# Threshold of the semaphore wait that paces the Pool engine's indirect gathers into the ring

A Trainium2 kernel in raw Bass, reviewed for correctness before it was run.

## The reference

~~~python
import numpy as np
import jax
import jax.numpy as jnp
def _softmax(x, axis=-1):
    return jax.nn.softmax(x, axis=axis)
def _gelu(x):
    return jax.nn.gelu(x, approximate=True)
def _silu(x):
    return jax.nn.silu(x)
def _sigmoid(x):
    return jax.nn.sigmoid(x)
def _layernorm(x, axis=-1, eps=1e-05):
    m = jnp.mean(x, axis=axis, keepdims=True)
    v = jnp.var(x, axis=axis, keepdims=True)
    return (x - m) / jnp.sqrt(v + eps)
def _scatter_add(tgt, idx, src, axis=0):
    return tgt.at[idx].add(src)
def _segment_sum(src, seg, n):
    return jax.ops.segment_sum(src, seg, n)
kernel_name = 'mk_gps_d1_gnn_r32_65b0d6'
def setup_inputs(seed: int=0):
    np.random.seed(seed)
    _w = jnp.asarray
    def _rec_inputs():
        import jax
        import jax.numpy as jnp
        _gk = jax.random.key(seed)
        x = -0.0002117 + 1 * jax.random.normal(jax.random.fold_in(_gk, 1), (3125, 256), jnp.float32)
        _s = jax.random.randint(jax.random.fold_in(_gk, 2), (25000,), 0, 3125, jnp.int32)
        _d = jax.random.randint(jax.random.fold_in(_gk, 3), (25000,), 0, 3125, jnp.int32)
        _loop = jnp.arange(3125, dtype=jnp.int32)
        src = jnp.concatenate([_s, _d, _loop])
        dst = jnp.concatenate([_d, _s, _loop])
        _o = jnp.argsort(dst, stable=True)
        src = src[_o]
        dst = dst[_o]
        edge_weight = jax.random.uniform(jax.random.fold_in(_gk, 12), (53125,), jnp.float32, 0.0, 1)
        return (x, src, dst, edge_weight)
    x, src, dst, edge_weight = _rec_inputs()
    def _L0_gnn_setup():
        import jax, jax.numpy as jnp
        import numpy as np
        N_NODES = 3125
        N_EDGES = 100000
        D_IN = 256
        D_OUT = 256
        key = jax.random.key(seed)
        k1, k2, k3, k4, k5 = jax.random.split(key, 5)
        X = jax.random.normal(k1, (N_NODES, D_IN), dtype=jnp.float32)
        edge_row = jax.random.randint(k2, (N_EDGES,), 0, N_NODES, dtype=jnp.int32)
        edge_col = jax.random.randint(k3, (N_EDGES,), 0, N_NODES, dtype=jnp.int32)
        edge_val = jax.random.uniform(k4, (N_EDGES,), dtype=jnp.float32)
        W = jax.random.normal(k5, (D_OUT, D_IN), dtype=jnp.float32) * (6.0 / (D_IN + D_OUT)) ** 0.5
        b = jnp.zeros((D_OUT,), dtype=jnp.float32)
        return {'X': X, 'edge_row': edge_row, 'edge_col': edge_col, 'edge_val': edge_val, 'W': W, 'b': b}
    _L0_gnn_all = _L0_gnn_setup()
    _L0_gnn_in = {k: v for k, v in _L0_gnn_all.items() if k in ('W', 'b')}
    del _L0_gnn_all
    def _L0_mix_setup():
        import jax, jax.numpy as jnp
        import numpy as np
        N, F, C, H = (32, 128, 256, 8)
        D = C // H
        EPS_ATTN = 1e-06
        EPS_LN = 1e-05
        def layer_norm(x, g, b):
            mu = jnp.mean(x, axis=-1, keepdims=True)
            var = jnp.var(x, axis=-1, keepdims=True)
            return (x - mu) * jax.lax.rsqrt(var + EPS_LN) * g + b
        key = jax.random.key(seed)
        ks = jax.random.split(key, 8)
        s = 1.0 / np.sqrt(C)
        return {'x': jax.random.normal(ks[0], (N, F, C), jnp.float32), 'Wqkv': jax.random.uniform(ks[1], (3 * C, C), jnp.float32, -s, s), 'ln1_g': jnp.ones((C,), jnp.float32), 'ln1_b': jnp.zeros((C,), jnp.float32), 'W1': jax.random.uniform(ks[2], (C, C), jnp.float32, -s, s), 'b1': jax.random.uniform(ks[3], (C,), jnp.float32, -s, s), 'W2': jax.random.uniform(ks[4], (C, C), jnp.float32, -s, s), 'b2': jax.random.uniform(ks[5], (C,), jnp.float32, -s, s), 'ln2_g': jnp.ones((C,), jnp.float32), 'ln2_b': jnp.zeros((C,), jnp.float32)}
    _L0_mix_all = _L0_mix_setup()
    _L0_mix_in = {k: v for k, v in _L0_mix_all.items() if k in ('Wqkv', 'ln1_g', 'ln1_b', 'W1', 'b1', 'W2', 'b2', 'ln2_g', 'ln2_b')}
    del _L0_mix_all
    def _L0_ffn_setup():
        import math
        import jax, jax.numpy as jnp
        import numpy as np
        CAPACITY_FACTOR = 1.25
        TOP_K = 2
        LN_EPS = 1e-05
        def _layer_norm(x, gamma, beta):
            mu = jnp.mean(x, axis=-1, keepdims=True)
            var = jnp.var(x, axis=-1, keepdims=True)
            return (x - mu) * jax.lax.rsqrt(var + LN_EPS) * gamma + beta
        key = jax.random.key(seed)
        ks = jax.random.split(key, 4)
        B, S, D, F, E = (8, 128, 256, 512, 8)
        x = jax.random.normal(ks[0], (B, S, D), dtype=jnp.float32)
        Wr = jax.random.normal(ks[1], (D, E), dtype=jnp.float32) / np.sqrt(D)
        br = jnp.zeros((E,), jnp.float32)
        W1 = jax.random.normal(ks[2], (E, D, F), dtype=jnp.float32) / np.sqrt(D)
        b1 = jnp.zeros((E, F), jnp.float32)
        W2 = jax.random.normal(ks[3], (E, F, D), dtype=jnp.float32) / np.sqrt(F)
        b2 = jnp.zeros((E, D), jnp.float32)
        gamma = jnp.ones((D,), jnp.float32)
        beta = jnp.zeros((D,), jnp.float32)
        return {'x': x, 'Wr': Wr, 'br': br, 'W1': W1, 'b1': b1, 'W2': W2, 'b2': b2, 'gamma': gamma, 'beta': beta}
    _L0_ffn_all = _L0_ffn_setup()
    _L0_ffn_in = {k: v for k, v in _L0_ffn_all.items() if k in ('Wr', 'br', 'W1', 'b1', 'W2', 'b2', 'gamma', 'beta')}
    del _L0_ffn_all
    return {'x': x, 'src': src, 'dst': dst, 'edge_weight': edge_weight, 'L0_gnn_W': _L0_gnn_in['W'], 'L0_gnn_b': _L0_gnn_in['b'], 'L0_mix_Wqkv': _L0_mix_in['Wqkv'], 'L0_mix_ln1_g': _L0_mix_in['ln1_g'], 'L0_mix_ln1_b': _L0_mix_in['ln1_b'], 'L0_mix_W1': _L0_mix_in['W1'], 'L0_mix_b1': _L0_mix_in['b1'], 'L0_mix_W2': _L0_mix_in['W2'], 'L0_mix_b2': _L0_mix_in['b2'], 'L0_mix_ln2_g': _L0_mix_in['ln2_g'], 'L0_mix_ln2_b': _L0_mix_in['ln2_b'], 'L0_ffn_Wr': _L0_ffn_in['Wr'], 'L0_ffn_br': _L0_ffn_in['br'], 'L0_ffn_W1': _L0_ffn_in['W1'], 'L0_ffn_b1': _L0_ffn_in['b1'], 'L0_ffn_W2': _L0_ffn_in['W2'], 'L0_ffn_b2': _L0_ffn_in['b2'], 'L0_ffn_gamma': _L0_ffn_in['gamma'], 'L0_ffn_beta': _L0_ffn_in['beta']}
def reference(x, src, dst, edge_weight, L0_gnn_W, L0_gnn_b, L0_mix_Wqkv, L0_mix_ln1_g, L0_mix_ln1_b, L0_mix_W1, L0_mix_b1, L0_mix_W2, L0_mix_b2, L0_mix_ln2_g, L0_mix_ln2_b, L0_ffn_Wr, L0_ffn_br, L0_ffn_W1, L0_ffn_b1, L0_ffn_W2, L0_ffn_b2, L0_ffn_gamma, L0_ffn_beta):
    import jax
    import jax.numpy as jnp
    def _L0_gnn_ref(X, edge_row, edge_col, edge_val, W, b):
        import jax, jax.numpy as jnp
        import numpy as np
        N_NODES = 3125
        N_EDGES = 100000
        D_IN = 256
        D_OUT = 256
        msgs = edge_val[:, None] * X[edge_col]
        h = jax.ops.segment_sum(msgs, edge_row, num_segments=N_NODES)
        return h @ W.T + b
    def _L0_mix_ref(x, Wqkv, ln1_g, ln1_b, W1, b1, W2, b2, ln2_g, ln2_b):
        import jax, jax.numpy as jnp
        import numpy as np
        N, F, C, H = (32, 128, 256, 8)
        D = C // H
        EPS_ATTN = 1e-06
        EPS_LN = 1e-05
        def layer_norm(x, g, b):
            mu = jnp.mean(x, axis=-1, keepdims=True)
            var = jnp.var(x, axis=-1, keepdims=True)
            return (x - mu) * jax.lax.rsqrt(var + EPS_LN) * g + b
        n, f, c = x.shape
        qkv = jnp.einsum('nfc,oc->nfo', x, Wqkv)
        q, k, v = jnp.split(qkv, 3, axis=-1)
        q = q.reshape(n, f, H, D)
        k = k.reshape(n, f, H, D)
        v = v.reshape(n, f, H, D)
        q = jax.nn.elu(q) + 1.0
        k = jax.nn.elu(k) + 1.0
        kv = jnp.einsum('nshd,nshm->nhmd', k, v)
        ksum = jnp.sum(k, axis=1)
        z = 1.0 / (jnp.einsum('nlhd,nhd->nlh', q, ksum) + EPS_ATTN)
        t = jnp.einsum('nlhd,nhmd,nlh->nlhm', q, kv, z)
        t = t.reshape(n, f, c)
        x1 = layer_norm(t + x, ln1_g, ln1_b)
        h = jax.nn.gelu(jnp.einsum('nfc,oc->nfo', x1, W1) + b1, approximate=False)
        y = jnp.einsum('nfc,oc->nfo', h, W2) + b2
        return layer_norm(y + x1, ln2_g, ln2_b)
    def _L0_ffn_ref(x, Wr, br, W1, b1, W2, b2, gamma, beta):
        import math
        import jax, jax.numpy as jnp
        import numpy as np
        CAPACITY_FACTOR = 1.25
        TOP_K = 2
        LN_EPS = 1e-05
        def _layer_norm(x, gamma, beta):
            mu = jnp.mean(x, axis=-1, keepdims=True)
            var = jnp.var(x, axis=-1, keepdims=True)
            return (x - mu) * jax.lax.rsqrt(var + LN_EPS) * gamma + beta
        B, S, D = x.shape
        E = Wr.shape[1]
        N = B * S
        K = TOP_K
        logits = jnp.mean(x, axis=1) @ Wr + br
        routing_weights = jax.nn.softmax(logits, axis=-1)
        capacity = float(math.ceil(N * CAPACITY_FACTOR / E))
        expected_loads = routing_weights.sum(axis=0) * (N / B)
        scale = jnp.where(expected_loads > capacity, capacity / expected_loads, 1.0)
        routing_weights = jax.nn.softmax(routing_weights * scale, axis=-1)
        rw_tok = jnp.broadcast_to(routing_weights[:, None, :], (B, S, E)).reshape(N, E)
        top_w, top_i = jax.lax.top_k(rw_tok, K)
        top_w = jax.nn.softmax(top_w, axis=-1)
        xf = x.reshape(N, D)
        h = jax.nn.gelu(jnp.einsum('nd,edf->enf', xf, W1) + b1[:, None, :], approximate=False)
        y = jnp.einsum('enf,efd->end', h, W2) + b2[:, None, :]
        w_dense = jnp.zeros((N, E), x.dtype).at[jnp.arange(N)[:, None], top_i].add(top_w)
        out = jnp.einsum('ne,end->nd', w_dense, y).reshape(B, S, D)
        out = _layer_norm(out + x, gamma, beta)
        return out
    xn = _layernorm(x, axis=-1)
    x = x + _L0_gnn_ref(xn, src, dst, edge_weight, L0_gnn_W, L0_gnn_b) + _L0_mix_ref(xn[None], L0_mix_Wqkv, L0_mix_ln1_g, L0_mix_ln1_b, L0_mix_W1, L0_mix_b1, L0_mix_W2, L0_mix_b2, L0_mix_ln2_g, L0_mix_ln2_b)[0]
    x = x + _L0_ffn_ref(_layernorm(x, axis=-1)[None], L0_ffn_Wr, L0_ffn_br, L0_ffn_W1, L0_ffn_b1, L0_ffn_W2, L0_ffn_b2, L0_ffn_gamma, L0_ffn_beta)[0]
    return x
_drawn_inputs = setup_inputs
def setup_inputs(seed=0):
    import zlib
    import numpy as np
    out = dict(_drawn_inputs(seed))
    spreads = {'L0_gnn_b': (0.0, 0.362),
     'L0_mix_ln1_g': (1.0, 0.2),
     'L0_mix_ln1_b': (0.0, 0.374),
     'L0_mix_ln2_g': (1.0, 0.2),
     'L0_mix_ln2_b': (0.0, 0.389),
     'L0_ffn_br': (0.0, 0.1),
     'L0_ffn_b1': (0.0, 0.8),
     'L0_ffn_b2': (0.0, 0.702),
     'L0_ffn_gamma': (1.0, 0.2),
     'L0_ffn_beta': (0.0, 0.446)}
    factors = {'L0_mix_Wqkv': 8.0, 'L0_mix_b1': 24.791, 'L0_mix_b2': 7.294, 'L0_ffn_Wr': 8.0}
    for name, (base, spread) in spreads.items():
        noise = np.random.default_rng([zlib.crc32(name.encode()), seed]).standard_normal(out[name].shape)
        drawn = base * np.exp(spread * noise) if base else spread * noise
        out[name] = jnp.asarray(drawn.astype(out[name].dtype))
    for name, factor in factors.items():
        out[name] = (out[name] * factor).astype(out[name].dtype)
    return out
~~~

## The kernel before

This version passed the check below.

Parts that the change does not touch are left out, as marked.

~~~python
import concourse.bass as bass
from concourse import mybir
from contextlib import ExitStack, contextmanager
def gps_layer_program(nc, x, row, col, weight, gnn_wT, gnn_b, qkv_wT, ln1_g, ln1_b, mix_w1T, mix_b1,
                      mix_w2T, mix_b2, ln2_g, ln2_b, router_w, router_b, exp_w1, exp_b1, exp_w2, exp_b2,
                      ffn_g, ffn_b, out, xg_dram):
    f32, bf16, i32, u32 = mybir.dt.float32, mybir.dt.bfloat16, mybir.dt.int32, mybir.dt.uint32
    f32r = mybir.dt.float32r
    ALU, ACT, AX = mybir.AluOpType, mybir.ActivationFunctionType, mybir.AxisListType
    P = 128
    N, C = out.shape
    TILES = x.shape[0] // P
    PAIRS = TILES // 2
    LAST = N - (TILES - 1) * P
    H, HD = 8, C // 8
    HH = H // 2
    CC = C // P
    EPS_ATTN, EPS_LN = 1e-6, 1e-5
    NE, FF = exp_w1.shape[0], exp_w1.shape[2]
    FJ = FF // P
    TOPK = 2
    CAPACITY = float(-(-N * 5 // (4 * NE)))
    EK = row.shape[1]
    GC = 13
    NG = EK // GC
    LC = 64
    assert NG * GC == EK and NG % 4 == 0 and TILES + GC + (TILES * (P - 1)) // P <= LC
    GS = 4
    SETS = NG // GS
    CH = GS * GC
    QS4, CQ = SETS // 2, 2 * CH
    assert CQ <= P and CH <= P // 2 and QS4 * TILES <= 512 and 2 * SETS * TILES + 2 * TILES <= 512
    HAND = 6
    HANDS = 3
    RC = HANDS * HAND
    ROUNDS = 2 * PAIRS
    SA = 3
    GA = SA * GS
    COLS_A = -(-(GA * GC * P - TILES * (P - 1)) // P)
    COLS = EK + TILES - 1
    STEPS_A, STEPS_B = 2 * TILES, TILES
    WIDE_A, WIDE_B = GA * STEPS_A, (NG - GA) * STEPS_B
    BIDS = -(-COLS // RC)
    HANDS_A = COLS_A // HAND
    PER = HAND // 2
    PAIRS_A = HANDS_A * PER
    LATER = NG - GA
    assert GA % 4 == 0 and COLS_A % HAND == 0 and COLS % 2 == 0 and COLS <= 512
    assert WIDE_A // 2 <= 512 and WIDE_B <= 512
    VE = P + HH
    NH = TOPK * FJ
    BLK = 2 * P
    UPS = 4
    NBLK = N // BLK
    EARLY = PAIRS // 2
    RIDE, RIDERS = 6, 9
# ... lines 57 to 59 left out
    with ctx:
        def sb(name, shape, dt=f32):
            return scope.enter_context(nc.sbuf_tensor(name, shape, dt))
        def sem(name):
            return ctx.enter_context(nc.semaphore(name))
        scope = ctx
        X = sb("X", [P, TILES * C])
        XN = sb("XN", [P, TILES * C])
        XS = sb("XS", [P, 2, C])
        ST = sb("ST", [P, TILES * 6])
        MV = sb("MV", [P, TILES, 2])
        SD = sb("SD", [P, TILES])
        RS = sb("RS", [P, TILES])
        NM = sb("NM", [P, TILES])
        ROWC = sb("ROWC", [P, 5, C])
# ... lines 75 to 86 left out
        RW = sb("RW", [P, CC, NE])
        RB = sb("RB", [1, NE])
# ... lines 89 to 91 left out
        XT = sb("XT", [P, CC, 2, P])
        XGS = sb("XGS", [P, 2, 2, C])
        QKVW = sb("QKVW", [P, CC, 3 * C])
        GW = sb("GW", [P, CC, C])
        L1G = sb("L1G", [P, CC])
        L1B = sb("L1B", [P, CC])
        GNB = sb("GNB", [P, C])
# ... lines 99 to 103 left out
        BID = sb("BID", [1, BIDS, -(-RC // 4) * 4], i32)
        VX = sb("VX", [P, 2, CC, VE])
        ARENA = sb("ARENA", [P, 8464])
# ... lines 107 to 116 left out
        WIDE = WIDE_A + WIDE_B
        EBIGF, EE = arena(0, EK), arena(EK, 2, WIDE)
        LB, DCB = arena(EK + 2 * WIDE, WIDE), arena(EK + 3 * WIDE, WIDE)
        CMP, F01 = arena(EK + 4 * WIDE, 2, COLS), arena(EK + 4 * WIDE + 2 * COLS, 2, SETS, TILES)
        OIB, ASB, LHB = arena(0, 2, GC, P), arena(3328, 2, GC, P), arena(6656, 2, GC, LC)
        RING, SEL = arena(0, RC, C), arena(4608, 2 * HAND, P)
        SW, SLO = arena(6144, COLS), arena(6144 + COLS, COLS)
        SPI, SLI, SIX = (arena(6144 + k * COLS, COLS).bitcast(i32) for k in (2, 3, 4))
        OWN = arena(6144 + 2 * COLS, COLS)
        assert EK + 4 * WIDE + 2 * COLS + 2 * SETS * TILES <= 8464 and 6144 + 5 * COLS <= 8464 and RC * C <= 4608
        scope = ctx.enter_context(ExitStack())
        EROW = sb("EROW", [P, EK], i32)
        ECOL = sb("ECOL", [P, EK], i32)
        EW = sb("EW", [P, EK])
        EBI = sb("EBI", [P, EK], i32)
        EBF = sb("EBF", [P, EK], bf16)
        LANE = sb("LANE", [P, EK])
        LCOL = sb("LCOL", [P, EK])
        EPC = sb("EPC", [P, EK])
        ECOLF, EROWF = LCOL, LANE
        SLOT = sb("SLOT", [P, EK])
        SLOTI = EBI
        TMPI = sb("TMPI", [P, EK], i32)
        JMAP = sb("JMAP", [P, NG])
        JPAIR = sb("JPAIR", [P, NG // 2])
        OH = sb("OH", [P, TILES, EK], bf16)
        MT = sb("MT", [P, SETS, TILES, GC], bf16)
        SELJ = sb("SELJ", [P, GS, P], bf16)
        PRD = sb("PRD", [P, 2, TILES, GC])
        LHA = sb("LHA", [P, 2, GC, LC])
        OIA = sb("OIA", [P, 2, GC, P])
        GSW = sb("GSW", [P, GA // 2 + 2, P])
        GSP = sb("GSP", [P, GA // 2 + 2, P])
        OJ = sb("OJ", [P, 2, COLS])
        sort_scope = scope
        scope = ctx.enter_context(ExitStack())
        CNT = sb("CNT", [P, QS4, TILES], bf16)
        TRI = sb("TRI", [P, 6, P], bf16)
        PLACE = sb("PLACE", [P, GS, GC])
        MKF = sb("MKF", [P, GC])
        MK = sb("MK", [P, GC], bf16)
# ... lines 158 to 160 left out
        TCH = sb("TCH", [P, SETS, TILES])
        LINC = sb("LINC", [P, SETS, TILES])
        LOFF = sb("LOFF", [P, SETS, TILES])
        LREL = sb("LREL", [P, SETS, TILES])
        S0 = sb("S0", [P, SETS, TILES])
        S0I = sb("S0I", [P, SETS, TILES], i32)
        TP = sb("TP", [P, SETS, TILES], bf16)
        DC = sb("DC", [P, SETS, TILES])
        DCA = sb("DCA", [P, SA, TILES])
        DD = sb("DD", [P, SETS - SA, TILES])
        L2 = sb("L2", [P, SA, 2, TILES])
        D2 = sb("D2", [P, SA, 2, TILES])
        CBF = sb("CBF", [P, 1, TILES])
        BW = sb("BW", [P, 1])
        NBI = sb("NBI", [P, 2, TILES], i32)
        NBF = sb("NBF", [P, 2, TILES])
        CBI = sb("CBI", [P, 2, TILES])
        CB = sb("CB", [P, 2, TILES])
        CBD = sb("CBD", [P, 2, TILES])
        CBP = sb("CBP", [P, 2])
        scope.close()
        scope = sort_scope
        ASA = sb("ASA", [P, 2, GC, P])
# ... lines 184 to 187 left out
        QT = sb("QT", [P, CC, TILES * P])
        NK = sb("NK", [P, 2, C])
        EXK = sb("EXK", [P, 2, C])
        KS = sb("KS", [P, 2, C])
        NQ = sb("NQ", [P, CC, 2 * P])
        QR = sb("QR", [P, CC, 2 * P])
        KR = sb("KR", [P, 2, C])
        EQ = sb("EQ", [P, CC, 2 * P])
        KVM = sb("KVM", [P, CC, VE])
        DEN = sb("DEN", [P, 2, H])
        RZ = sb("RZ", [P, 2, H])
        TX = sb("TX", [P, 2, C])
        TN = sb("TN", [P, 2, C])
# ... lines 201 to 205 left out
        HS = sb("HS", [P, CC, 2, P])
# ... lines 207 to 211 left out
        QH = sb("QH", [P, CC, (TILES - 1) * P + RIDERS * RIDE], f32r)
        QL = sb("QL", [P, CC, (TILES - 1) * P + RIDERS * RIDE], f32r)
        MEANR = sb("MEANR", [P, C])
        NMS = sb("NMS", [P, 1])
        MEAN = sb("MEAN", [P, CC])
        R = sb("R", [1, 12, NE])
        RI = sb("RI", [1, NE], u32)
        WB = sb("WB", [P, TOPK])
# ... lines 220 to 224 left out
        HF = sb("HF", [P, UPS, BLK + RIDE])
        Y = sb("Y", [P, 2, C])
        YN = sb("YN", [P, 2, C])
        YO = sb("YO", [P, 2, C])
# ... lines 229 to 238 left out
        HFH = [HFH0, sb("HFH1", [P, NH, BLK + RIDE], f32r)]
        HFL = [HFL0, sb("HFL1", [P, NH, BLK + RIDE], f32r)]
        ENDH = sb("ENDH", [P, NH, RIDERS * RIDE], f32r)
        ENDL = sb("ENDL", [P, NH, RIDERS * RIDE], f32r)
        bank = [ctx.enter_context(nc.psum_tensor(f"bank{n}", [P, 512], f32)) for n in range(8)]
        x_in = [sem(f"x_in{n}") for n in range(2)]
        w_in = sem("w_in")
        w12_in = sem("w12_in")
        epc_ready = sem("epc_ready")
        parts_ready = sem("parts_ready")
        gw_in = sem("gw_in")
        e_in = sem("e_in")
        iota_ready = sem("iota_ready")
        ones_ready = sem("ones_ready")
        pool_const = sem("pool_const")
        dve_const = sem("dve_const")
        stats_done = sem("stats_done")
        aggr_done = sem("aggr_done")
        std_ready = sem("std_ready")
        rstd_ready = sem("rstd_ready")
        xn_ready = sem("xn_ready")
        tp_done = [sem(f"tp_done{s}") for s in range(2)]
        xt_ready = [sem(f"xt_ready{s}") for s in range(2)]
        g_done = [sem(f"g_done{s}") for s in range(2)]
        xg_evac = [sem(f"xg_evac{s}") for s in range(2)]
        xg_out = [sem(f"xg_out{s}") for s in range(2)]
        dve_step = sem("dve_step")
        act_step = sem("act_step")
        pool_step = sem("pool_step")
        oh_made = sem("oh_made")
        counted = sem("counted")
        cnt_ready = sem("cnt_ready")
        prefix_done = sem("prefix_done")
        tp_ready = sem("tp_ready")
        m_ready = sem("m_ready")
        dd_ready = sem("dd_ready")
        ee_ready = sem("ee_ready")
        el_done = sem("el_done")
        lb_ready = sem("lb_ready")
        ed_done = sem("ed_done")
        ed_read = sem("ed_read")
        rank_done = [sem(f"rank_done{s}") for s in range(2)]
        rank_read = [sem(f"rank_read{s}") for s in range(2)]
        bid_cmp = sem("bid_cmp")
        bid_sum = sem("bid_sum")
        bid_ready = sem("bid_ready")
        lh_ready = sem("lh_ready")
        as_ready = sem("as_ready")
        ap_ready = sem("ap_ready")
        oi_ready = [sem(f"oi_ready{s}") for s in range(4)]
        grp_done = sem("grp_done")
        gs_ready = [sem(f"gs_ready{j}") for j in range(2)]
        oj_ready = [sem(f"oj_ready{j}") for j in range(2)]
        placed = [sem(f"placed{j}") for j in range(2)]
        lanes_ready = sem("lanes_ready")
        table_done = sem("table_done")
        slots_ready = sem("slots_ready")
        spread_out = sem("spread_out")
        x_biased = sem("x_biased")
        gathered = [sem(f"gathered{h}") for h in range(HANDS)]
        sel_ready = sem("sel_ready")
        chunk_mm = [sem(f"chunk_mm{s}") for s in range(2)]
        x_added = sem("x_added")
        a_tp = sem("a_tp")
        a_xt = sem("a_xt")
        kv_done = [sem(f"kv_done{s}") for s in range(2)]
        nk_ready = sem("nk_ready")
        ek_ready = sem("ek_ready")
        ks_ready = sem("ks_ready")
        kvacc_done = sem("kvacc_done")
        q_done = sem("q_done")
        nq_ready = sem("nq_ready")
        eq_ready = sem("eq_ready")
        qt_ready = sem("qt_ready")
        kv_summed = sem("kv_summed")
        kvm_ready = sem("kvm_ready")
        t_done = sem("t_done")
        var1 = sem("var1")
        sd1 = sem("sd1")
        nm1 = sem("nm1")
        x1_ready = sem("x1_ready")
        x1tp = sem("x1tp")
        x1t = sem("x1t")
        h_done = sem("h_done")
        hs_ready = sem("hs_ready")
        y_done = sem("y_done")
        y_used = sem("y_used")
        var2 = sem("var2")
        sd2 = sem("sd2")
        b_done = sem("b_done")
        f_stats = sem("f_stats")
        f_var = sem("f_var")
        f_sd = sem("f_sd")
        f_rstd = sem("f_rstd")
        f_xn = sem("f_xn")
        f_tp = sem("f_tp")
        f_qh = sem("f_qh")
        f_ql = sem("f_ql")
        nm_summed = sem("nm_summed")
        mean_done = sem("mean_done")
        mean_ready = sem("mean_ready")
        mean_turned = sem("mean_turned")
        mean_col = sem("mean_col")
        logits_done = sem("logits_done")
        r_shift = sem("r_shift")
        r_exp = sem("r_exp")
        topi_ready = sem("topi_ready")
        topw_ready = sem("topw_ready")
        wb_done = sem("wb_done")
        up_in = sem("up_in")
        down_in = sem("down_in")
        b2_in = sem("b2_in")
        fb1_ready = sem("fb1_ready")
        w2_scaled = sem("w2_scaled")
        up_done = sem("up_done")
        gelu_done = sem("gelu_done")
        end_high = sem("end_high")
        end_low = sem("end_low")
        hl_ready = sem("hl_ready")
        down_done = [sem(f"down_done{s}") for s in range(2)]
        y_read = [sem(f"y_read{s}") for s in range(2)]
        w1_split = sem("w1_split")
        b2_ready = sem("b2_ready")
        res_ready = sem("res_ready")
        v3_ready = sem("v3_ready")
        rs3_ready = sem("rs3_ready")
        yo_ready = [sem(f"yo_ready{s}") for s in range(2)]
        out_done = [sem(f"out_done{s}") for s in range(2)]
        WEIGHTS_IN = 16 * 12
        block = ctx.enter_context(nc.Block())
        def tile(t):
            return bass.ds(t * C, C)
        def toks(t, n=P):
            return bass.ds(t * P, n)
        X_PARTS = ((0, TILES // 2), (TILES // 2, TILES))
        BATCHES = ((0, 12), (12, TILES))
        AHEAD = 8
        EL_AFTER, LB_AFTER, ED_AFTER, BID_AFTER = (16, 16, 18), (17, 17, 19), (19, 20, 23), 24
        RANKS_FROM = 12
        EARLY_RANKS = (GA + 4) // 2
        ROOT_AFTER = 7
        W_PS = (NG - 4) * GC
        assert P + W_PS <= 512
        STEP_PAIRS = (PAIRS_A - PER) // LATER
        assert RC // 2 > PAIRS_A - STEP_PAIRS * LATER >= PER
        B_PAIRS = 7
        BREATH = 8
        B_FIRST = COLS // 2 - 12 - B_PAIRS * PAIRS
        def a_at(i):
            return PAIRS_A + (B_FIRST - PAIRS_A) * i // PAIRS
        assert all(a_at(i + 1) - a_at(i) >= 4 for i in range(PAIRS))
        def b_at(i):
            return B_FIRST + B_PAIRS * i
        TURNS = list(range(AHEAD)) + [TILES - 1] + list(range(AHEAD, TILES - 1))
        def place_of(t):
            return TURNS.index(t)
        def turned_tile(t):
            n = place_of(t)
            return bank[n if n < 4 else 6 + n % 2][:, 0:C]
        def rides(b):
            return 1 <= b <= RIDERS
        def width_of(b):
            return BLK + RIDE if rides(b) else BLK
        def block_at(b):
            return b * BLK + RIDE * min(max(b - 1, 0), RIDERS)
        def turned_into(q, t):
            if t < TILES - 1:
                return q[:, :, bass.ds(block_at(t // 2) + t % 2 * P, P)]
            return q[:, :, block_at(1):block_at(RIDERS + 1)].rearrange("p c (b w) -> p c b w", w=BLK + RIDE)[:, :, :, BLK:BLK + RIDE]
        def turned_from(t):
            turned = turned_tile(t).rearrange("p (c n) -> p c n", n=P)
            if t < TILES - 1:
                return turned
            return turned[:, :, 0:RIDERS * RIDE].rearrange("p c (b w) -> p c b w", w=RIDE)
        def batch_of(t):
            return next(n for n, (lo, hi) in enumerate(BATCHES) if lo <= t < hi)
        def with_block(b):
            return [t for t in (AHEAD + 2 * b, AHEAD + 2 * b + 1) if t < TILES - 1]
        iota_ps, ew_ps = bank[4][:, 0:P], bank[4][:, P:P + W_PS]
        def before(G):
            return G - 4 if G < GA else G - 2
        def turn(G):
            return G % 4 if G < GA else G % 2
        def buffer_of(a, b, G):
            return (a if turn(G) < 2 else b)[:, turn(G) % 2, :, :]
        def weighed(G):
            return G // 2 + 1 if G < GA else GA // 2 + G - GA + 1
        def moved(G):
            return 2 * (G // 4) + G % 2 + 1
        def upto(n):
            return STEP_PAIRS * n
        PIECES = ((0, WIDE_A // 2), (WIDE_A // 2, WIDE_A), (WIDE_A, WIDE))
        def piece_bank(n, k):
            return bank[6 + (3 * n + k) % 2]
        def held(G):
            return G // 2 if G < GA else GA // 2 + G // 2 % 2
        def pair_bank(pair):
            return bank[(2 if pair < PAIRS_A else 6) + pair % 2]
        def landed(c):
            r, at = divmod(c, RC)
            return gathered[at // HAND], 16 * (r * HAND + at % HAND + 1)
        def per_chunk(m, G, n):
            return m[:, G * GC:(G + 1) * GC].rearrange("p (k o) -> p k o", o=1).to_broadcast([P, GC, n])
        def per_row(n):
            return iota_ps[:, 0:n].rearrange("p (o m) -> p o m", o=1).to_broadcast([P, GC, n])
        class Chain:
            def __init__(self, eng, s):
                self.eng, self.s, self.n, self.local = eng, s, 0, 0
            def mark(self, ins):
                ins.then_inc(self.s, 1)
                self.n = self.n + 1
                self.local += 1
            def settle(self):
                self.eng.wait_ge(self.s, self.n)
            def link(self, ins):
                self.mark(ins)
                self.settle()
            @contextmanager
            def loop(self, trips, per, first=0):
                base = self.n
                with self.eng.Fori(first, first + trips) as i:
                    self.n, self.local = i * per + (base - first * per), 0
                    yield i
                    assert self.local == per, (self.local, per)
                self.n = base + trips * per
        @block.sync
        def _(sp):
            sp.dma_start(EROW[:, :], row).then_inc(e_in, 16)
            sp.dma_start(ECOL[:, :], col).then_inc(e_in, 16)
            sp.dma_start(EW[:, :], weight).then_inc(e_in, 16)
            for n, (lo, hi) in enumerate(X_PARTS):
                sp.dma_start(X[:, lo * C:hi * C].rearrange("p (t c) -> p t c", c=C),
                             x[lo * P:hi * P, :].rearrange("(t p) c -> p t c", p=P)).then_inc(x_in[n], 16)
            sp.dma_start(GW[:, :, :], gnn_wT.rearrange("(c p) o -> p c o", p=P)).then_inc(gw_in, 16)
            sp.dma_start(QKVW[:, :, :], qkv_wT.rearrange("(c p) o -> p c o", p=P)).then_inc(w_in, 16)
            sp.dma_start(L1G[:, :], ln1_g).then_inc(w_in, 16)
            sp.dma_start(L1B[:, :], ln1_b).then_inc(w_in, 16)
            for dst, src in ((B2R, mix_b2), (L2G, ln2_g), (L2B, ln2_b),
                             (FG, ffn_g), (FB, ffn_b), (GNB[:, :], gnn_b)):
                sp.dma_start(dst, src.to_broadcast([P, C])).then_inc(w_in, 16)
            sp.dma_start(B1C[:, :], mix_b1).then_inc(w_in, 16)
            sp.dma_start(RW[:, :, :], router_w.rearrange("(c p) o -> p c o", p=P)).then_inc(w_in, 16)
            sp.dma_start(RB[:, :], router_b).then_inc(w_in, 16)
            def store_xg(h, q, n=2):
                for s in range(n):
                    sp.wait_ge(xg_evac[s], 2 * h + (q + 1))
                sp.dma_start(xg_dram[bass.ds((4 * h + 2 * q) * P, n * P), :].rearrange("(t p) c -> p t c", p=P),
                             XGS[:, q, 0:n, :]).then_inc(xg_out[q], 16)
            with sp.Fori(0, PAIRS // 2) as h:
                store_xg(h, 0)
                store_xg(h, 1)
            store_xg(PAIRS // 2, 0, n=1)
            sp.wait_ge(slots_ready, 2)
            sp.dma_start(W1[:, :, :], mix_w1T.rearrange("(c p) o -> p c o", p=P)).then_inc(w12_in, 16)
            sp.dma_start(W2[:, :, :], mix_w2T.rearrange("(c p) o -> p c o", p=P)).then_inc(w12_in, 16)
            sp.dma_start(FB1A[:, :, :], exp_b1.rearrange("e p j -> p e j")).then_inc(up_in, 16)
            for e in range(NE):
                sp.wait_ge(chunk_mm[0], PAIRS_A // 2 + 1 + (e + 1) * (RC // 2))
                sp.dma_start(FW1A[:, e, :, :], exp_w1[e, :, :].rearrange("(c p) f -> p c f", p=P)).then_inc(up_in, 16)
            sp.wait_ge(topi_ready, 1)
            chosen = [sp.value_load(RI[0:1, e:e + 1], min_val=0, max_val=NE - 1) for e in range(TOPK)]
            for e, v in enumerate(chosen):
                sp.dma_start(FW2[:, e * FJ:(e + 1) * FJ, :], exp_w2[bass.ds(v, 1), :, :].rearrange("e (j p) d -> p (e j) d", p=P)).then_inc(down_in, 16)
            for e, v in enumerate(chosen):
                sp.dma_start(FB2[:, e, :], exp_b2[bass.ds(v, 1), :].to_broadcast([P, C])).then_inc(b2_in, 16)
            def store_out(b, s, rows=P):
                sp.wait_ge(yo_ready[s], b + 1)
                sp.dma_start(out[bass.ds((2 * b + s) * P, rows), :], YO[0:rows, s, :]).then_inc(out_done[s], 16)
            with sp.Fori(0, NBLK) as b:
                store_out(b, 0)
                store_out(b, 1)
            store_out(NBLK, 0, LAST)
            for s in range(2):
                sp.wait_ge(out_done[s], 16 * (NBLK + (s == 0)))
        @block.gpsimd
        def _(pool):
            chain = Chain(pool, pool_step)
            chain.mark(pool.iota(iota_i[:, :], pattern=[[1, COLS]], base=0, channel_multiplier=0))
            chain.mark(pool.iota(local_i[:, :], pattern=[[0, 1]], base=0, channel_multiplier=1))
            chain.settle()
            pool.tensor_copy(iota[:, :], iota_i[:, 0:P]).then_inc(iota_ready, 1)
            pool.memset(onesb[:, :], 1.0)
            pool.memset(zerosb[:, :], 0.0).then_inc(ones_ready, 1)
            for m in (ident, ones, zeros, before_me, hmask):
                chain.mark(pool.memset(m[:, :], 0.0 if m.name in ("ident", "zeros") else 1.0))
            chain.mark(pool.memset(TRI[:, :, :], 1.0))
            chain.mark(pool.memset(RS8[:, :, :], 1.0))
            chain.mark(pool.memset(eps_ln[:, :], EPS_LN))
            chain.mark(pool.memset(mhalf[:, :], -0.5))
            chain.mark(pool.memset(VX[:, :, :, :], 1.0))
            chain.settle()
            chain.mark(pool.affine_select(out=ident[:, :], in_=ident[:, :], compare_op=ALU.not_equal, fill=1.0,
                                          base=0, pattern=[[-1, P]], channel_multiplier=1))
            chain.mark(pool.affine_select(out=before_me[:, :], in_=before_me[:, :], compare_op=ALU.is_ge, fill=0.0,
                                          base=-1, pattern=[[1, P]], channel_multiplier=-1))
            for base, cm, hs in ((0, 1, -HD), (HD - 1, -1, HD)):
                chain.link(pool.affine_select(out=hmask[:, 0:P].rearrange("p (h d) -> p h d", d=HD),
                                              in_=hmask[:, 0:P].rearrange("p (h d) -> p h d", d=HD),
                                              compare_op=ALU.is_ge, fill=0.0, base=base,
                                              pattern=[[hs, HH], [0, HD]], channel_multiplier=cm))
                chain.link(pool.affine_select(out=hmask[:, P:VE], in_=hmask[:, P:VE],
                                              compare_op=ALU.is_ge, fill=0.0, base=base,
                                              pattern=[[hs, HH]], channel_multiplier=cm))
            chain.mark(pool.memset(RS8[:, :, 0:1], 0.0))
            for h in range(2):
                halves = TRI[:, h, :].rearrange("p (u c) -> p u c", u=2)
                chain.mark(pool.affine_select(out=halves, in_=halves, compare_op=ALU.is_ge, fill=0.0,
                                              base=h * CH - 1, pattern=[[0, 2], [1, P // 2]], channel_multiplier=-1))
                for kind in range(2):
                    for u in range(2):
                        groups = TRI[:, 2 * (kind + 1) + h, u * P // 2:u * P // 2 + CH].rearrange("p (j k) -> p j k", k=GC)
                        chain.mark(pool.affine_select(out=groups, in_=groups, compare_op=ALU.is_ge, fill=0.0,
                                                      base=h * CH + kind * GC - 1, pattern=[[GC, GS], [0, GC]],
                                                      channel_multiplier=-1))
            chain.settle()
            pool.tensor_copy(iota_c[:, :], iota_i[:, :]).then_inc(pool_const, 1)
            def rank_table(n):
                pool.tensor_tensor(MT[:, n, :, :], TP[:, n, :].rearrange("p (b o) -> p b o", o=1).to_broadcast([P, TILES, GC]),
                                   MK[:, :].rearrange("p (o k) -> p o k", o=1).to_broadcast([P, TILES, GC]), ALU.mult).then_inc(m_ready, 1)
            pool.wait_ge(tp_ready, 1)
            for n in range(SETS):
                rank_table(n)
            pool.wait_ge(parts_ready, 1)
            chain.link(pool.tensor_tensor(EPC[:, :], ECOLF[:, :], EROWF[:, :], ALU.add))
            pool.tensor_tensor(EPC[:, :], EPC[:, :], EBIGF[:, :], ALU.add).then_inc(epc_ready, 1)
            pool.wait_ge(dd_ready, 1)
            def spread_rows(n, m, sets, width, lo, hi):
                shape = [P // 2, sets, GS, width]
                first_chunk = PLACE[0:P // 2, :, 0:1].rearrange("p (o j) k -> p o j k", o=1).to_broadcast(shape)
                pool.tensor_tensor(EE[0:P // 2, n, lo:hi].rearrange("p (s j b) -> p s j b", s=sets, j=GS),
                                   m.rearrange("p s (o b) -> p s o b", o=1).to_broadcast(shape),
                                   first_chunk, ALU.mult).then_inc(ee_ready, 1)
            for n, (first, later) in enumerate(((L2, LOFF[0:P // 2, SA:SETS, :]), (D2, DD[0:P // 2, :, :]))):
                spread_rows(n, first[0:P // 2, :, :, :].rearrange("p s h b -> p s (h b)"), SA, STEPS_A, 0, WIDE_A)
                spread_rows(n, later, SETS - SA, STEPS_B, WIDE_A, WIDE)
            pool.wait_ge(w_in, WEIGHTS_IN)
            chain.link(pool.tensor_tensor(L2B, L2B, GNB[:, :], ALU.add))
            for t in range(TILES):
                pool.wait_ge(xn_ready, t + 1)
                pool.tensor_tensor(X[:, tile(t)], X[:, tile(t)], L2B, ALU.add).then_inc(x_biased, 1)
            def group_columns(G):
                pool.wait_ge(lh_ready, G + 1)
                if before(G) >= 0:
                    pool.wait_ge(grp_done, before(G) + 1)
                lh, into = buffer_of(LHA, LHB, G), buffer_of(ASA, ASB, G)
                made = pool.tensor_tensor(into[:, :, LC:2 * LC], lh, per_chunk(EPC, G, LC), ALU.mult)
                if G < GA and G % 2:
                    made = pool.tensor_tensor(into[:, :, 0:LC], lh, per_chunk(EW, G, LC), ALU.mult)
                made.then_inc(ap_ready, 1)
            def gather(c):
                r, at = divmod(c, RC)
                k = at % HAND
                if r and k % 2 == 0:
                    pair = (c - RC) // 2
                    pool.wait_ge(chunk_mm[pair % 2], pair // 2 + 1)
                pool.indirect_dma_start(RING[:, at, :], None, xg_dram,
                                        bass.IndirectOffsetOnAxis(ap=SIX[:, c:c + 1], axis=0)
                                        ).then_inc(gathered[at // HAND], 16)
            pool.wait_ge(epc_ready, 1)
            for G in range(GA + 1):
                group_columns(G)
            pool.wait_ge(slots_ready, 1)
            pool.wait_ge(xg_out[0], 16 * (PAIRS // 2 + 1))
            pool.wait_ge(xg_out[1], 16 * (PAIRS // 2))
            issued = 0
            for n in range(LATER):
                so_far = min(COLS_A, 2 * upto(n + 1) + 8)
                for c in range(issued, so_far):
                    gather(c)
                issued = so_far
                if n + 1 < LATER:
                    group_columns(GA + n + 1)
            for c in range(issued, COLS_A):
                gather(c)
            pool.wait_ge(slots_ready, 2)
            for c in range(COLS_A, COLS):
                if (c - COLS_A) % BREATH == 0:
                    pool.wait_ge(*landed(c - 1))
                if c == COLS_A + RC:
                    pool.wait_ge(spread_out, 1)
                gather(c)
            def residuals(t):
                pool.wait_ge(f_tp, place_of(t) + 1)
                pool.tensor_tensor(XN[:, tile(t)], XN[:, tile(t)], B2C[:, :], ALU.add).then_inc(res_ready, 1)
                pool.tensor_tensor(X[:, tile(t)], X[:, tile(t)], FB, ALU.add).then_inc(res_ready, 1)
            def rstd3(n, s):
                pool.wait_ge(v3_ready, n + 1)
                pool.tensor_tensor(RS3[:, s:s + 1], VE3[:, s:s + 1], mhalf[:, :], ALU.pow).then_inc(rs3_ready, 1)
            def collect(b):
                at = slice((b - 1) * RIDE, b * RIDE)
                pool.wait_ge(hl_ready, b * NH + NH)
                pool.tensor_copy(ENDH[:, :, at], HFH[b % 2][:, :, BLK:BLK + RIDE]).then_inc(end_high, 1)
                pool.tensor_copy(ENDL[:, :, at], HFL[b % 2][:, :, BLK:BLK + RIDE]).then_inc(end_low, 1)
            pool.wait_ge(b2_ready, 1)
            pool.wait_ge(mean_done, 1)
            residuals(0)
            residuals(1)
            collect(1)
            for t in range(2, TILES):
                residuals(t)
                rstd3(t - 2, t % 2)
# ... lines 640 to 644 left out
        def _(act):
# ... lines 646 to 713 left out
            for n in range(LATER):
                G = GA + n
# ... lines 716 to 854 left out
        def _(dve):
            chain = Chain(dve, dve_step)
            V = nc.vector
# ... lines 858 to 1095 left out
            def select(t, k):
                at = bass.ds(t * HAND + k, 1)
                ins = V.tensor_scalar(SEL[:, t % 2 * HAND + k, :], iota[:, :], SLO[:, at], SW[:, at], ALU.is_equal, ALU.mult)
                if k == HAND - 1 or t * HAND + k == COLS - 1:
                    ins.then_inc(sel_ready, 1)
            def add(base, c):
# ... lines 1102 to 1109 left out
            def columns(lo, hi):
                for c in range(2 * lo, 2 * hi):
                    t, k = divmod(c, HAND)
                    if c % RC == 0:
                        base[0] = targets(c // RC, min(RC, COLS - c))
                    add(base[0], c)
                    if c + 2 * HAND < (2 * PAIRS_A if hi <= PAIRS_A else COLS):
                        select(t + 2, k)
            def first_hands(t):
                for h in (t, t + 1):
                    for k in range(HAND):
                        select(h, k)
            column_buckets()
# ... lines 1123 to 1125 left out
            for n in range(LATER):
                G = GA + n
# ... lines 1128 to 1403 left out
        def _(pe):
            T = nc.tensor
# ... lines 1406 to 1458 left out
            def rank(g):
                pe.wait_ge(m_ready, 2 * g // GS + 1)
                for s in range(2):
                    G = 2 * g + s
# ... lines 1463 to 1467 left out
            def late_rank(q):
                G = 2 * EARLY_RANKS + q
# ... lines 1470 to 1537 left out
            def pairs(lo, hi):
                for pair in range(lo, hi):
                    t, j = divmod(pair, PER)
                    r, h = divmod(t, HANDS)
                    if j == 0:
                        pe.wait_ge(sel_ready, t + 1)
                        pe.wait_ge(gathered[h], 16 * (r * HAND + min(HAND, COLS - t * HAND)))
                    if pair >= 2:
                        pe.wait_ge(x_added, 2 * (pair - 1))
                    for u in range(2):
                        k = 2 * j + u
                        ins = T.matmul(pair_bank(pair)[:, u * C:(u + 1) * C], SEL[:, t % 2 * HAND + k, :], RING[:, h * HAND + k, :],
                                       start=True, stop=True)
                    ins.then_inc(chunk_mm[pair % 2], 1)
# ... lines 1552 to 1564 left out
            for n in range(LATER):
                G = GA + n
# ... lines 1567 to 1780 left out
def kernel(**inputs):
# ... lines 1782 to 1813 left out
    for name, a in laid.items():
        a = _np.ascontiguousarray(a)
        arrays[f"in_{name}"] = a
        args.append(nc.dram_tensor(f"in_{name}", a.shape, _mybir.dt.from_np(a.dtype), kind="ExternalInput").ap())
    f32 = _mybir.dt.float32
    args.append(nc.dram_tensor("out_0", (n, c), f32, kind="ExternalOutput").ap())
    args.append(nc.dram_tensor("xg_rows", (tiles * 128, c), f32, kind="Internal").ap())
# ... lines 1821 to 1824 left out
~~~

## The change

The Pool engine issues 440 indirect gathers into an 18-slot ring, and past `COLS_A` it pauses every `BREATH` columns so that only a bounded number is in flight. This version relaxes that pause. It resumes once the count shows the newest gather on its hand has begun to signal, instead of waiting for all sixteen of its increments. TensorE still waits for the full count of a hand before it reads the ring.

~~~diff
--- before.py
+++ after.py
@@ -435,9 +435,9 @@
         def pair_bank(pair):
             return bank[(2 if pair < PAIRS_A else 6) + pair % 2]
         def landed(c):
             r, at = divmod(c, RC)
-            return gathered[at // HAND], 16 * (r * HAND + at % HAND + 1)
+            return gathered[at // HAND], 16 * (r * HAND + at % HAND) + 1
         def per_chunk(m, G, n):
             return m[:, G * GC:(G + 1) * GC].rearrange("p (k o) -> p k o", o=1).to_broadcast([P, GC, n])
         def per_row(n):
             return iota_ps[:, 0:n].rearrange("p (o m) -> p o m", o=1).to_broadcast([P, GC, n])
~~~

## The check

The check is the build for the chip, then a run in the instruction-level simulator with its race detector on. The run must end, and the outputs must be finite and agree with the reference within bounds. The ways it can end:

A. it passes
B. a data race: two accesses to the same memory (SBUF, PSUM or DRAM) that nothing orders, a PSUM bank conflict among them
C. a semaphore race: a wait that different increments can meet, or an increment or clear that is not ordered with a wait and can change what the wait sees
D. deadlock or hang: instructions wait on each other for ever, whether the build finds the cycle, the simulator stops, or the run times out
E. NaN or inf turns up in an output or on the way
F. wrong values: finite, but they differ from the reference by more than the check allows
G. a read of memory that was never written or still holds another tile's data, or an access out of bounds
H. the build refuses the kernel: no space, an operand or instruction that the hardware rules do not allow, or a check of the builder such as low-precision accumulation
I. the chip stops the program with an error

## The review, before the run

Only `landed(c)` changes. Its one visible use is `pool.wait_ge(*landed(c - 1))` in the loop from `COLS_A` to `COLS`. The question is whether that wait orders any data, and whether the new threshold is still well defined.

**Numbers.** With 53125 edges, EK = 416, NG = 32, TILES = 25, COLS = 440, COLS_A = 132, RC = 18 and HAND = 6. The wait runs at c = 132, 140, ..., 436, which is 39 times. At c = 132 the newest gather is column 131: round 7, hand 0, k = 5. The old threshold was 768 and the new one is 753, and 48 gathers (768) have been issued on `gathered[0]`. At c = 140 the newest is column 139 on hand 2, k = 1. The old threshold was 704 and the new one is 689, with 44 gathers issued.

**RING, gather to matmul.** PE waits on its own line, `pe.wait_ge(gathered[h], 16 * (r * HAND + min(HAND, COLS - t * HAND)))`. That is the full total for the hand and does not use `landed`. The tail t = 73 has two columns, handled by the `min`. Safe.

**RING, matmul to next gather.** A slot is refilled after `pool.wait_ge(chunk_mm[pair % 2], pair // 2 + 1)`. That wait is taken at even k and covers both columns of the pair. PE signals `chunk_mm` only after its full-count wait, so the earlier gather into the slot has also landed. Both write-after-read and write-after-write are ordered without the pause.

**PE's wait against later increments.** The next round's gathers on a hand come after `chunk_mm` from that hand's previous round, which is after PE's wait. No later increment can fill PE's count. Safe and unchanged.

**Indices and source.** `SIX` is covered by `slots_ready` (1, then 2), and `xg_dram` by the two `xg_out` waits. `spread_out` at c = 150 is untouched. After the loop Pool works on XN, X and the HF buffers behind their own semaphores. Nothing visible there depends on a gather having landed.

**Deadlock.** The threshold is 15 lower and remains below what has been issued. It cannot wait longer than before.

**Descriptor pressure.** The pause still leaves roughly eight gathers outstanding. The stretch before `COLS_A` has no such pause and passed.

**Least trusted place: the meaning of 16k+1.** Every gather on these semaphores adds 16. If the increment is taken as one step per DMA, the count is always a multiple of 16. Reaching 16k+1 then needs the same k+1 completions as 16(k+1), so the two waits are equivalent. No other set of whole increments meets it, because removing any issued gather leaves at most 16k.

On the chip this is different. The Trainium skill's DMA page says sixteen engines each post +1 and that an intermediate value does not tell which bytes have landed. At c = 140, 17 of the 32 increments from columns 138 and 139 would do, in any mix. A detector that models single engine increments, or rejects a threshold inside one DMA's increment, would report a semaphore race. That is the main way this can fail, since the wait protects no bytes.

Numerics, shapes, allocation and instruction forms are unchanged. The wait value stays an ordinary integer, and no rule in view requires the builder to refuse it.

Chances: A 0.60, B 0.05, C 0.26, D 0.02, E 0.01, F 0.01, G 0.01, H 0.03, I 0.01.

Forecast: A

## The result

The version failed with a semaphore race.

~~~text
SemaphoreRace: Pool (I-871) waits for semaphore $168 gathered0 >= 753, which can be met part-way through Pool (I-851) (incremented it to 688), Pool (I-854) (incremented it to 704), Pool (I-858) (incremented it to 720), Pool (I-861) (incremented it to 736), Pool (I-865) (incremented it to 752), Pool (I-868) (incremented it to 768): on hardware the wait may pass before all of it has landed.
~~~

## The repair

A later version passed the same check. Against the failing version:

~~~diff
--- before.py
+++ after.py
@@ -376,20 +376,20 @@
         EL_AFTER, LB_AFTER, ED_AFTER, BID_AFTER = (16, 16, 18), (17, 17, 19), (19, 20, 23), 24
         RANKS_FROM = 12
         EARLY_RANKS = (GA + 4) // 2
         ROOT_AFTER = 7
         W_PS = (NG - 4) * GC
         assert P + W_PS <= 512
         STEP_PAIRS = (PAIRS_A - PER) // LATER
         assert RC // 2 > PAIRS_A - STEP_PAIRS * LATER >= PER
         B_PAIRS = 7
-        BREATH = 8
         B_FIRST = COLS // 2 - 12 - B_PAIRS * PAIRS
+        BREATHS = set(range(COLS_A, 2 * B_FIRST, 2 * HAND)) | set(range(2 * B_FIRST, COLS, 8))
         def a_at(i):
             return PAIRS_A + (B_FIRST - PAIRS_A) * i // PAIRS
         assert all(a_at(i + 1) - a_at(i) >= 4 for i in range(PAIRS))
         def b_at(i):
             return B_FIRST + B_PAIRS * i
         TURNS = list(range(AHEAD)) + [TILES - 1] + list(range(AHEAD, TILES - 1))
         def place_of(t):
             return TURNS.index(t)
         def turned_tile(t):
@@ -430,19 +430,19 @@
         PIECES = ((0, WIDE_A // 2), (WIDE_A // 2, WIDE_A), (WIDE_A, WIDE))
         def piece_bank(n, k):
             return bank[6 + (3 * n + k) % 2]
         def held(G):
             return G // 2 if G < GA else GA // 2 + G // 2 % 2
         def pair_bank(pair):
             return bank[(2 if pair < PAIRS_A else 6) + pair % 2]
         def landed(c):
             r, at = divmod(c, RC)
-            return gathered[at // HAND], 16 * (r * HAND + at % HAND) + 1
+            return gathered[at // HAND], 16 * (r * HAND + at % HAND + 1)
         def per_chunk(m, G, n):
             return m[:, G * GC:(G + 1) * GC].rearrange("p (k o) -> p k o", o=1).to_broadcast([P, GC, n])
         def per_row(n):
             return iota_ps[:, 0:n].rearrange("p (o m) -> p o m", o=1).to_broadcast([P, GC, n])
         class Chain:
             def __init__(self, eng, s):
                 self.eng, self.s, self.n, self.local = eng, s, 0, 0
             def mark(self, ins):
                 ins.then_inc(self.s, 1)
@@ -606,19 +606,19 @@
                 for c in range(issued, so_far):
                     gather(c)
                 issued = so_far
                 if n + 1 < LATER:
                     group_columns(GA + n + 1)
             for c in range(issued, COLS_A):
                 gather(c)
             pool.wait_ge(slots_ready, 2)
             for c in range(COLS_A, COLS):
-                if (c - COLS_A) % BREATH == 0:
+                if c in BREATHS:
                     pool.wait_ge(*landed(c - 1))
                 if c == COLS_A + RC:
                     pool.wait_ge(spread_out, 1)
                 gather(c)
             def residuals(t):
                 pool.wait_ge(f_tp, place_of(t) + 1)
                 pool.tensor_tensor(XN[:, tile(t)], XN[:, tile(t)], B2C[:, :], ALU.add).then_inc(res_ready, 1)
                 pool.tensor_tensor(X[:, tile(t)], X[:, tile(t)], FB, ALU.add).then_inc(res_ready, 1)
             def rstd3(n, s):
~~~

## Which parts matter

Each of these was run through the same check:

- only the part of the repair at lines 439 to 439 (from `return gathered[at // HAND], 16 * (r * HAND + at % HAND) + 1`) of the failing version: passed the check

## Why

**The fault.** The change to `landed` lowers the threshold of the wait `pool.wait_ge(*landed(c - 1))` to `16 * (r * HAND + at % HAND) + 1`. Each gather adds 16 to its hand's semaphore through `).then_inc(gathered[at // HAND], 16)`. A threshold of 16k + 1 falls inside the increments of the gathers still in flight.

**The arithmetic.** At c = `COLS_A` = 132 the newest gather is column 131. With `RC` = 18 and `HAND` = 6, `divmod(131, 18)` gives r = 7 and at = 5, so the semaphore is `gathered[0]`. The threshold is 16 · 47 + 1 = 753, the number in the message.

Round 7 of hand 0 is columns 126 to 131, which raise the semaphore to 688, 704, 720, 736, 752 and 768. These are the six increments the message lists. Earlier rounds of the hand are settled. A slot is refilled only after `chunk_mm`, and TensorE signals `chunk_mm` only after its own full-count wait on that hand. So 672 is certain when round 7 begins.

**Why it is a race.** A DMA's 16 is not one step. The Trainium skill's DMA page says that a DMA is split over up to 16 engines that finish independently, and that only the full 16 means all the data has landed. From 672, the wait needs 81 of the six gathers' 96 steps. The 15 missing steps can belong to any of the six gathers. The value 753 therefore does not say that any one of them has landed, and different increments can meet it. The tool says this in its own words: "on hardware the wait may pass before all of it has landed".

The old value, 768, is everything issued on `gathered[0]` at that point, so only complete landing can meet it. The same holds at c = 140. There the newest column is 139 on hand 2, 704 is all that was issued, and the new 689 needs only 17 of the 32 steps of columns 138 and 139. The tool reports only the first wait. The later ones have the same form.

**The repair.** Restoring `16 * (r * HAND + at % HAND + 1)` removes the fault, and the run with that line alone passed. It is a cure and not a way round the checker. The semaphore of the newest gather must then hold every increment issued on it, so no partial mix can meet the wait.

The lines that replace `BREATH` with `BREATHS` have nothing to do with the race. They move the pauses: with `B_FIRST` = 124, they come every 12 columns from 132 to 240 and every 8 from 248 on. That makes 34 pauses in place of 39, the first still at c = 132.

**Not settled.** The wait orders no bytes in the lines shown. TensorE waits for the hand's full count before it reads `RING`, and slot reuse goes through `chunk_mm`. Whether the outputs would still have been right with the partial threshold is not shown. What the pause must bound, whether queue space or timing, is not stated in the code shown.

## On a chip

By the Trainium skill's DMA page, the wait could pass on a chip while some engines of the gathers have not yet written. In the code shown no read or slot reuse depends on this wait, so the visible effect would be looser pacing, not wrong bytes. Whether the extra gathers in flight could overfill anything is not shown.

## The review in hindsight

The review named the cause but chose another letter. It worked out 753 against 768 issued at c = 132, and it cited the page's rule that an intermediate value does not tell which bytes have landed. It also wrote that a detector that "rejects a threshold inside one DMA's increment, would report a semaphore race".

What went wrong is the weight given to the case "If the increment is taken as one step per DMA, the count is always a multiple of 16", in which "the two waits are equivalent". The deduction is right under its condition, but the condition contradicts the sixteen separate steps the review cites a paragraph later. The 0.60 on A leans on that condition.

The remark that "the wait protects no bytes" is right for the code shown and bears on a data race. A semaphore race of this kind asks whether different increments can meet the wait. The code and the DMA page answer this before any run: `then_inc(..., 16)` against a threshold of 16k + 1, with six gathers in flight on one semaphore, leaves 15 steps free to be missing from any of them.

The rest holds up: the full-count waits on TensorE, slot reuse through `chunk_mm`, and no added deadlock.

## What to carry to other kernels

When a change touches a wait on a DMA semaphore, check that the threshold is a whole multiple of 16 and that no uncounted transfer on that semaphore can add steps before all the counted ones have landed. A value inside a DMA's 16 can be met by different mixes of engine steps from the transfers in flight. The checker reported this wait as a semaphore race although the code shown hangs no data on it. To pace transfers more loosely with a wait that orders no data, change where or how often the full-count wait is taken, as the later version's `BREATHS` does, and leave the threshold at the full count.
